# A change to a kernel

A Trainium2 kernel in Tile. Each change is traced through the code before it is run; then its result is given, and at the end why.

## The kernel

This version passes the check below. Parts that the changes do not touch are left out, as marked.

~~~python
from contextlib import ExitStack
import concourse.bass as bass
import concourse.tile as tile
from concourse import mybir
from concourse.bass import ds
from concourse.masks import make_identity
from concourse._compat import with_exitstack
F32 = mybir.dt.float32
BF16 = mybir.dt.bfloat16
I32 = mybir.dt.int32
AF = mybir.ActivationFunctionType
ALU = mybir.AluOpType
AX = mybir.AxisListType
ENG = mybir.EngineType
PSUM = bass.MemoryType.PSUM
P = 128
T = 11
U = 4
W = 64
S = 64
F = 512
D = 128
HEADS = 4
EPS = 1e-5
SLOPE = 0.2
CH = D // HEADS
# ... lines 27 to 41 left out
):
    nc = tc.nc
    N = x.shape[0]
# ... lines 45 to 47 left out
    assert E % T == 0 and E % SUP == 0 and x.shape[1] == D and H == 2 * D
    R = E // T
    NF, tail = divmod(R, P)
    sizes = [P] * NF + [tail] * (tail > 0)
    NCH = len(sizes)
    NB = -(-N // P)
    NS = -(-NB // 2)
    NA = max(N + W, NB * D)
    def grouped(most):
        made, n0 = [], 0
        while n0 < N:
            nb = min(most, (N - n0) // P)
            made.append((n0, P, nb) if nb else (n0, N - n0, 1))
            n0 += P * nb if nb else N - n0
        return made
    groups, duos = grouped(4), grouped(2)
    assert len(duos) == NS or (len(duos) == NS + 1 and duos[-2][2] == 1)
    done_at = [min(NCH, -(-(n0 + rows * nb) * NCH // N) + LATE) for n0, rows, nb in groups]
    const = ctx.enter_context(tc.tile_pool(name="const", bufs=1))
    dram = ctx.enter_context(tc.tile_pool(name="dram", bufs=1, space=bass.MemoryType.DRAM))
    edge_stack = ctx.enter_context(ExitStack())
    edge_pool = edge_stack.enter_context(tc.tile_pool(name="edges", bufs=1))
    setup = ctx.enter_context(ExitStack())
    setup_pool = setup.enter_context(tc.tile_pool(name="setup", bufs=1))
# ... lines 72 to 82 stand in the diff
    t3d = dram.tile([N + W, 2 * HEADS], F32)
    adj = dram.tile([NS, P, NB * 2 * P], BF16)
    ea_rows = edge_attr.rearrange("(r t) d -> r (t d)", t=T)
    def store(table, t, n0, rows, nb, eng=nc.sync):
        eng.dma_start(table[n0 : n0 + rows * nb].rearrange("(b p) d -> p b d", p=rows), t[:rows, :nb, :])
    def gather(to, table, index, t, K):
        nc.gpsimd.indirect_dma_start(
            out=to, out_offset=None, in_=table,
            in_offset=bass.IndirectOffsetOnAxis(ap=index[:K, t : t + 1], axis=0))
# ... lines 92 to 95 left out
    ident = const.tile([P, P], F32)
    make_identity(nc, ident)
# ... lines 98 to 103 left out
    w0i = const.tile([1, NCH], I32)
    bad = const.tile([1, 3], F32)
    slow = const.tile([1, 1], I32)
    xn = const.tile([P, NB, D], F32)
    degc = const.tile([P, 2 * NS], F32)
    def load_x(eng):
        for n0, rows, nb in groups:
            eng.dma_start(xn[:rows, n0 // P : n0 // P + nb, :],
                          x[n0 : n0 + rows * nb].rearrange("(b p) d -> p b d", p=rows))
    todo_dma = []
    def later(to, of, odd=False):
        todo_dma.append((to, of, odd))
    def flush_dma(eng):
        for to, of, odd in todo_dma:
# ... lines 118 to 123 left out
    def load(ap, shape, name, pool=const):
        t = pool.tile(shape, F32, name=name)
        later(t, ap)
        return t
# ... lines 128 to 222 left out
    def prepare_chunks(prep, pps):
# ... lines 224 to 226 left out
        ends = prep.tile([P, 2, NCH], F32, name="ends")
# ... lines 228 to 232 left out
        for k, op, res in ((0, ALU.min, w0b), (1, ALU.max, w1b)):
# ... lines 234 to 258 left out
        for (n0, rows, nb), at in zip(groups, done_at):
# ... lines 260 to 273 left out
    def transposed(pool, pps, t, rows, nb, name, G=4):
# ... lines 275 to 282 left out
    def layernorm(pool, t, to, rows, nb):
        st = pool.tile([P, 4, 6], F32, name="st")
        mv = pool.tile([P, 4, 2], F32, name="mv")
        for b in range(nb):
            nc.vector.bn_stats(st[:rows, b, :], t[:rows, b, :])
        for b in range(nb):
            nc.vector.bn_aggr(mv[:rows, b, :], st[:rows, b, :])
        yield
        rs = pool.tile([P, 4], F32, name="rs")
        nc.scalar.activation(rs[:rows, :nb], mv[:rows, :nb, 1], AF.Sqrt, bias=eps[:rows])
        yield
        nc.vector.reciprocal(rs[:rows, :nb], rs[:rows, :nb])
        for b in range(nb):
            nc.vector.tensor_scalar(to[:rows, b, :], t[:rows, b, :], mv[:rows, b, 0:1], rs[:rows, b : b + 1],
                                    op0=ALU.subtract, op1=ALU.mult)
        yield
    def update(pool, po, n0, rows, nb, plus=None, G=4):
        xb = xn[:, n0 // P : n0 // P + nb, :]
        t = pool.tile([P, G, D], F32, name="res")
        nc.vector.tensor_add(t[:rows, :nb], po[:rows, :nb], (xb if plus is None else plus)[:rows, :nb])
        yield from layernorm(pool, t, xb, rows, nb)
        return xb
# ... lines 305 to 311 left out
    def node0(agg, pool, pps, n0, rows, nb, G=4):
# ... lines 313 to 317 left out
        xb = xn[:, b0 : b0 + nb, :]
# ... lines 319 to 333 left out
        xb = yield from update(pool, po, n0, rows, nb, m, G)
# ... lines 335 to 345 left out
    def node1(acc, parts, pool, pps, n0, rows, nb):
# ... lines 347 to 356 left out
        rec = pool.tile([P, F], F32, name="rec")
# ... lines 358 to 377 left out
        xb = xn[:, b0 : b0 + nb, :]
# ... lines 379 to 387 left out
        xb = yield from update(pool, po, n0, rows, nb, m)
# ... lines 389 to 395 left out
        v = pool.tile([P, 4, D], F32, name="res")
        for b in range(nb):
            nc.vector.scalar_tensor_tensor(v[:rows, b, :], beV[:rows], degc[:rows, b0 + b : b0 + b + 1], pv[:rows, b, :],
                                           op0=ALU.mult, op1=ALU.add)
        yield
        if parts is None:
            store(t2, v, n0, rows, nb)
            vT = yield from transposed(pool, pps, v, rows, nb, "vT")
            nc.vector.tensor_copy(acc[:, 0, cols], vT[:, :n])
        else:
            to = [p[:, b0 : b0 + nb, :] for p in parts]
# ... lines 407 to 409 left out
            yield from split(to, v, v, rows, nb)
    def node2(acc, al, pool, pps, n0, rows, nb, G=4, hT=None):
# ... lines 412 to 418 left out
        nc.gpsimd.tensor_add(m[:rows, :nb], xn[:rows, b0 : b0 + nb, :], c2b[:rows].unsqueeze(1).to_broadcast([rows, nb, D]))
        yield
        po = pps.tile([P, 4, D], F32, name="na")
        for b in range(nb):
# ... lines 423 to 428 stand in the diff
            nc.tensor.matmul(ph[:rows, b, :], xT[:, b * rows : (b + 1) * rows], Wgs, start=True, stop=True)
        yield
        if keep:
            hs = acc[:, 0, n0 : n0 + nb * D].rearrange("p (b d) -> p b d", d=D)
        else:
            hs = pool.tile([P, G, HW], F32, name="hs")
        nc.scalar.copy(hs[:rows, :nb, :D], ph[:rows, :nb])
        yield
        for k in range(2):
            pr = pool.tile([P, G, D], F32, name="pr")
            nc.vector.tensor_mul(pr[:rows, :nb], hs[:rows, :nb, :D],
                                 att[:rows, k : k + 1, :].to_broadcast([rows, nb, D]))
            nc.vector.tensor_reduce(al[:rows, k, b0 : b0 + nb, :],
                                    pr[:rows, :nb].rearrange("p b (h c) -> p b h c", h=HEADS), AX.X, ALU.add)
        if keep:
            for c, of in ((slice(0, D), hs), (slice(D, HW), al[:, 0, b0 : b0 + nb, :])):
# ... lines 445 to 451 stand in the diff
        nc.vector.tensor_scalar(neg, al[:, 0], -1.0, None, op0=ALU.mult)
        lastrows = N - (NB - 1) * P
        for k, a in enumerate((al[:, 0], neg)):
            if NB > 1:
                nc.vector.tensor_reduce(ends[:, k, :], a[:, : NB - 1].rearrange("p b h -> p h b"), AX.X, ALU.max)
                nc.vector.tensor_max(ends[:lastrows, k, :], ends[:lastrows, k, :], a[:lastrows, NB - 1, :])
            else:
                nc.vector.memset(ends[:, k, :], -3.0e38)
                nc.vector.tensor_copy(ends[:lastrows, k, :], a[:lastrows, 0, :])
        pe = pps.tile([P, P], F32, name="na")
        nc.tensor.transpose(pe[: 2 * HEADS, :], ends.rearrange("p k h -> p (k h)"), ident)
        end = one.tile([2 * HEADS, 1], F32, name="end")
        nc.vector.tensor_reduce(end, pe[: 2 * HEADS, :], AX.X, ALU.max)
        pe = pps.tile([P, P], F32, name="na")
        nc.tensor.transpose(pe[:, : 2 * HEADS], end.to_broadcast([2 * HEADS, P]), ident[: 2 * HEADS, : 2 * HEADS])
        endb = one.tile([P, 2, HEADS], F32, name="endb")
        nc.vector.tensor_copy(endb.rearrange("p k h -> p (k h)"), pe[:, : 2 * HEADS])
        mid = one.tile([P, HEADS], F32, name="mid")
# ... lines 470 to 472 left out
    def shift3(acc, al, one, pool, pps):
        hn = acc[:, 2, 0 : NB * D].rearrange("p (b d) -> p b d", d=D)
        for n0, rows, nb in groups:
            nc.scalar.dma_start(hn[:rows, n0 // P : n0 // P + nb, :],
                                t3[n0 : n0 + rows * nb, 0:D].rearrange("(b p) d -> p b d", p=rows))
        endb, mid = middle(al, one, pps)
        ad = one.tile([P, NB, 2 * HEADS], F32, name="ad")
# ... lines 480 to 483 left out
        for n0, rows, nb in groups:
# ... lines 485 to 494 left out
        for n0, rows, nb in groups:
# ... lines 496 to 498 left out
            nc.vector.tensor_mul(
                m[:rows, :nb].rearrange("p b (h c) -> p b h c", h=HEADS),
                hn[:rows, b0 : b0 + nb].rearrange("p b (h c) -> p b h c", h=HEADS),
                es[:rows, b0 : b0 + nb, :].unsqueeze(3).to_broadcast([rows, nb, HEADS, D // HEADS]))
            pt = pps.tile([P, F], F32, name="na")
            for b in range(nb):
                nc.tensor.transpose(pt[:, b * rows : (b + 1) * rows], m[:rows, b, :], ident[:rows, :rows])
            nc.scalar.copy(acc[:, 1, n0 : n0 + n], pt[:, :n])
            pd = pps.tile([P, F], F32, name="na")
            for b in range(nb):
                nc.tensor.transpose(pd[:HEADS, b * rows : (b + 1) * rows], es[:rows, b0 + b, :], ident[:rows, :rows])
            nc.scalar.copy(acc[:HEADS, 0, n0 : n0 + n], pd[:HEADS, :n])
    def node3(acc, pool, pps, n0, rows, nb):
        n = rows * nb
        cols = slice(n0, n0 + n)
        rec = pool.tile([HEADS, F], F32, name="rec")
        nc.vector.reciprocal(rec[:, :n], acc[:HEADS, 0, cols])
        yield
        pr = pps.tile([P, F], F32, name="na")
        nc.tensor.matmul(pr[:, :n], sel, rec[:, :n], start=True, stop=True)
        yield
        oT = pool.tile([P, F], F32, name="oT")
        nc.vector.tensor_mul(oT[:, :n], acc[:, 1, cols], pr[:, :n])
        yield
        po = pps.tile([P, 4, D], F32, name="na")
        for b in range(nb):
            nc.tensor.transpose(po[:rows, b, :], oT[:, b * rows : (b + 1) * rows], ident)
# ... lines 526 to 532 stand in the diff
        nc.vector.tensor_mul(o[:rows, :nb], o[:rows, :nb], gb[1])
        nc.vector.tensor_add(o[:rows, :nb], o[:rows, :nb], gb[2])
# ... lines 535 to 542 stand in the diff
    def general():
        with ExitStack() as st:
            gp = st.enter_context(tc.tile_pool(name="gacc", bufs=1))
            acc = gp.tile([P, 3, NA], F32, name="gacc")
            for k in range(3):
                nc.vector.memset(acc[:, k, :], 0.0)
            load_x(nc.scalar)
            wide = gp.tile([P, F], F32, name="wide")
            nc.gpsimd.iota(wide, pattern=[[1, F]], base=0, channel_multiplier=0,
                           allow_small_or_imprecise_dtypes=True)
            src_i = gp.tile([P, NCH, T], I32, name="src_i")
            dst_i = gp.tile([P, NCH, T], I32, name="dst_i")
            chunked(src_i, src, 0)
            chunked(dst_i, dst, -1)
            row_i = gp.tile([P, NCH], I32, name="row_i")
            nc.gpsimd.iota(row_i, pattern=[[P, NCH]], base=0, channel_multiplier=1)
            nc.vector.tensor_scalar(row_i, row_i, float(R - 1), None, op0=ALU.min)
            def edges(name, rows_of):
                with tc.tile_pool(name=f"{name}s", bufs=1) as ep, \
                        tc.tile_pool(name=f"{name}sp", bufs=1, space=PSUM) as eps, \
                        tc.For_i(0, NCH, 1) as c:
                    index = ep.tile([P, T], I32, name="index")
                    nc.vector.tensor_copy(index, src_i[:, ds(c, 1), :].rearrange("p c t -> p (c t)"))
                    node = ep.tile([P, T], F32, name="node")
                    nc.vector.tensor_copy(node, dst_i[:, ds(c, 1), :].rearrange("p c t -> p (c t)"))
                    ri = ep.tile([P, 1], I32, name="ri")
                    nc.vector.tensor_copy(ri, row_i[:, ds(c, 1)])
                    sums = rows_of(ep, eps, index, node, ri)
                    for b in range(0, N, F):
# ... lines 572 to 586 left out
            def nodes(name, fn):
                with tc.tile_pool(name=f"{name}g", bufs=1) as pool, \
                        tc.tile_pool(name=f"{name}gp", bufs=2, space=PSUM) as pps:
                    for g in groups:
                        drain(fn(pool, pps, *g))
            def after0(pool, pps, n0, rows, nb):
# ... lines 593 to 596 left out
                cols = slice(n0, n0 + rows * nb)
                agg = pool.tile([P, F], F32, name="agg")
                nc.vector.tensor_copy(agg[:, : rows * nb], acc[:, 1, cols])
                nc.vector.memset(acc[:, 0:2, cols], 0.0)
                yield from node0(agg, pool, pps, n0, rows, nb)
            def rows0(ep, eps, index, node, ri):
                g = ep.tile([P, T, D], F32, name="g")
                for t in range(T):
                    gather(g[:, t, :], x, index, t, P)
                return [(0, P, [lambda t: ones, lambda t: g[:, t, :]])]
            def rows1(ep, eps, index, node, ri):
                ea = ep.tile([P, T, D], F32, name="ea")
                gather(ea.rearrange("p t d -> p (t d)"), ea_rows, ri, 0, P)
                g = ep.tile([P, T, H], F32, name="g1")
                for t in range(T):
                    gather(g[:, t, :], t1, index, t, P)
                for t in range(T):
                    pt = eps.tile([P, P], F32, name="tp")
                    nc.tensor.transpose(pt, ea[:, t, :], ident)
# ... lines 616 to 621 left out
                return [(0, P, [lambda t: g[:, t, 0:P], lambda t: g[:, t, P:H], lambda t: ea[:, t, :]])]
            def rows2(ep, eps, index, node, ri):
                g = ep.tile([P, T, D], F32, name="g")
                for t in range(T):
# ... lines 626 to 632 stand in the diff
                nc.vector.tensor_scalar(node_i, node, 0.0, None, op0=ALU.max)
                d = ep.tile([P, T, 2 * HEADS], F32, name="d3")
# ... lines 635 to 641 stand in the diff
                gh = g[:, :, :D].rearrange("p t (h c) -> p t h c", h=HEADS)
                nc.vector.tensor_mul(gh, gh, e.unsqueeze(3).to_broadcast([P, T, HEADS, D // HEADS]))
                return [(1, P, [lambda t: g[:, t, :D]]), (0, HEADS, [lambda t: e[:, t, :]])]
            edges("g0", rows0)
# ... lines 646 to 652 left out
            with tc.tile_pool(name="g3o", bufs=1) as one, tc.tile_pool(name="g3op", bufs=2, space=PSUM) as pps:
                drain(shift3(acc, al, one, one, pps))
            edges("g3", rows3)
            nodes("g3", lambda *a: node3(acc, *a))
    def fast():
        def value(c, *engines):
            return nc.values_load(w0i[0:1, c : c + 1], engines=list(engines), min_val=0, max_val=N - 1,
                                  skip_runtime_bounds_check_because="it is the least of some nodes' numbers")
        class Nodes:
            def __init__(self, fn, which, at):
                self.fn, self.left, self.now = fn, list(zip(which, at)), None
            def step(self, c, n):
                for _ in range(n):
                    if self.now is None:
                        if not self.left or self.left[0][1] > c + 1:
                            return
                        self.now = self.fn(*self.left.pop(0)[0])
# ... lines 670 to 673 left out
            def rest(self):
# ... lines 675 to 683 left out
        def onehot(ep, c, bufs=2):
            K = sizes[c]
# ... lines 686 to 694 left out
        def product(ps, parts, a, lo, hi, n):
            for k in range(lo, hi):
                b, part = divmod(k, 3)
                nc.tensor.matmul(ps[:, :n], parts[part][:, b, :], a(b)[:, :n], start=k == 0, stop=k == 3 * NB - 1)
        def dense0(stack):
            NSUP = E // SUP
            LO = 2 * NB
# ... lines 702 to 706 left out
            with tc.tile_pool(name="d0e", bufs=1) as ep:
                fi = ep.tile([1, NSUP], I32, name="fi")
                ff = ep.tile([1, NSUP], F32, name="ff")
                with nc.allow_non_contiguous_dma(reason="one element a stretch of edges"):
# ... lines 711 to 713 left out
                with tc.tile_pool(name="d0ep", bufs=1, space=PSUM) as pps:
                    pt = [pps.tile([P, F], F32, name=f"na{a}") for a in range(0, NSUP, F)]
                    for k, a in enumerate(range(0, NSUP, F)):
                        n = min(F, NSUP - a)
                        nc.tensor.matmul(pt[k][:, :n], ones[0:1, :], ff[:, a : a + n], start=True, stop=True)
                        nc.scalar.copy(firsts[:, a : a + n], pt[k][:, :n])
            with tc.tile_pool(name="d0o", bufs=1) as one, tc.tile_pool(name="d0", bufs=1) as ep, \
                    tc.tile_pool(name="d0n", bufs=1) as pool, \
                    tc.tile_pool(name="d0b", bufs=2, space=PSUM) as bps, \
                    tc.tile_pool(name="d0s", bufs=2, space=PSUM) as sps, \
                    tc.tile_pool(name="d0p", bufs=2, space=PSUM) as pps:
                eye = one.tile([P, 4, P], BF16, name="eye")
                dst_e, src_e = (v.rearrange("(e o) -> e o", o=1) for v in (dst, src))
                at1, sup, at2, slots, table, made, ohs, A = {}, {}, {}, {}, {}, {}, {}, {}
                def search(sb):
                    n = ep.tile([P, 2], F32, name="n1", bufs=2)
                    less = ep.tile([P, NSUP], F32, name="less")
                    for k in range(2):
                        nc.vector.tensor_scalar(less, firsts, nodes_of[:, 2 * sb + k : 2 * sb + k + 1], None,
                                                op0=ALU.is_lt, op1=ALU.add, accum_out=n[:, k : k + 1])
                    nc.vector.tensor_scalar(n, n, -1.0, 0.0, op0=ALU.add, op1=ALU.max)
                    at1[sb] = ep.tile([P, 2], I32, name="at1", bufs=3)
                    nc.vector.tensor_scalar(at1[sb], n, float(SUP), None, op0=ALU.mult)
                    sup[sb] = ep.tile([P, 2, SUP], I32, name="sup", bufs=2)
                    for k in range(2):
                        gather(sup[sb][:, k, :], dst_e, at1[sb], k, P)
                def find(sb):
                    n = ep.tile([P, 2], F32, name="n2", bufs=2)
                    less = ep.tile([P, NSUP], F32, name="less")
                    for k in range(2):
                        nc.vector.scalar_tensor_tensor(
                            less[:, :SUP], sup[sb][:, k, :], nodes_of[:, 2 * sb + k : 2 * sb + k + 1], ones[:, 0:1].to_broadcast([P, SUP]),
                            op0=ALU.is_lt, op1=ALU.mult, accum_out=n[:, k : k + 1])
                    nc.vector.tensor_add(n, n, at1[sb])
                    at2[sb] = ep.tile([P, 2], I32, name="at2", bufs=2)
                    nc.vector.tensor_scalar(at2[sb], n, float(E - S), None, op0=ALU.min)
                    slots[sb] = ep.tile([P, 2, 2, S], I32, name="slots", bufs=2)
                    for k in range(2):
                        for j, of in enumerate((dst_e, src_e)):
                            gather(slots[sb][:, k, j, :], of, at2[sb], k, P)
                    del at1[sb], sup[sb]
                def sort(sb):
                    d, s = slots[sb][:, :, 0, :], slots[sb][:, :, 1, :]
                    mine = ep.tile([P, 2, S], F32, name="mine")
# ... lines 758 to 760 left out
                    if 2 * sb + 2 > R0:
                        k0 = 2 * sb - R0 // 2 * 2
                        of = ep.tile([P, 2, S], I32, name="of")
                        nc.vector.tensor_tensor(of, s, mine, ALU.mult)
                        nc.sync.dma_start(slot_src[k0 : k0 + 2].rearrange("b p s -> p b s"), of)
                        none = ep.tile([P, 2, S], F32, name="none")
# ... lines 767 to 792 left out
                def make(g, j):
                    sb, i = divmod(g, STEPS)
                    if i == 0 and j == 0:
                        A[sb] = ep.tile([P, LO, P], BF16, name="A", bufs=2)
                    ps = bps.tile([P, 2, F], F32, name="pa")
# ... lines 798 to 805 left out
                parts = [xs[:, k] for k in range(3)]
# ... lines 807 to 837 left out
                for k in (0, 3):
                    nc.gpsimd.tensor_copy(eye[:, k, :], ident)
# ... lines 840 to 843 left out
                todo = Nodes(lambda n0, rows, nb: node0(aggs.pop(n0), pool, pps, n0, rows, nb, 2), duos,
                             [n0 // (2 * P) + 3 for n0, rows, nb in duos])
                side = [chain, prepare_weights(pps), prepare_chunks(one, pps)]
                def aside(n):
                    for _ in range(n):
                        while side and next(side[0], side) is side:
                            side.pop(0)
                for sb in range(NS + 1):
                    ps, terms = None, 3 * NB
                    if sb > 0:
                        ps = sps.tile([P, 2 * P], F32, name="sum")
                        n_sum = min(2 * P, NB * P - (sb - 1) * 2 * P)
                        a_sum = A[sb - 1].rearrange("p (l k) q -> p l (k q)", k=2)
                    for i in range(STEPS):
                        g = sb * STEPS + i
                        if g == 2:
                            flush_dma(nc.sync)
                            for c in range(6):
                                load_edges(c)
                        due = [(1, sort, 1), (1, turn, 1), (2, find, 2), (2, search, 3), (3, find, 3), (3, search, 4),
                               (3, sort, 2), (3, turn, 2)] if sb == 0 else [
                            (0, search, sb + 4), (0, find, sb + 3), (0, sort, sb + 2), (2, turn, sb + 2)]
                        for at, fn, of in due:
                            if at == i and of < NS:
# ... lines 868 to 870 left out
                        for j in range(QN // (2 * QI)):
                            if sb < NS:
                                make(g, j)
                            if ps is not None:
                                k, of = i * (QN // (2 * QI)) + j, STEPS * (QN // (2 * QI))
                                product(ps, parts, lambda b: a_sum[:, b, :], k * terms // of, (k + 1) * terms // of, n_sum)
# ... lines 877 to 881 left out
                        ohs.pop(g, None)
                    if sb > 0:
                        for n0, rows, nb in duo(sb - 1):
                            aggs[n0] = pool.tile([P, 2 * P], F32, name="agg", bufs=2)
                            o = n0 - (sb - 1) * 2 * P
                            nc.scalar.copy(aggs[n0][:, : rows * nb], ps[:, o : o + rows * nb])
                        del A[sb - 1]
                    if sb < NS:
                        k0, k1 = 4 * sb, min(4 * sb + 4, LO)
                        own = ep.tile([P, 4, P], BF16, name="own")
                        nc.gpsimd.tensor_add(own[:, : k1 - k0], A[sb][:, k0:k1, :], eye[:, : k1 - k0])
# ... lines 893 to 898 left out
        def dense2(parts, node, left):
            most = groups[-2][0] // P if len(groups) > 2 else NB
            Q = -(-most // 4)
            cuts = [*range(Q, most, Q), most] + [NB] * (most < NB)
            hT, A, sums = {}, {}, {}
            with tc.tile_pool(name="d2", bufs=4) as ep, tc.tile_pool(name="d2n", bufs=1) as pool, \
                    tc.tile_pool(name="d2s", bufs=4, space=PSUM) as sps, \
                    tc.tile_pool(name="d2p", bufs=2, space=PSUM) as pps:
                todo = Nodes(lambda *g: node(pool, pps, *g, 2, hT.pop(g[0])), duos, [n0 // (2 * P) + 1 for n0, rows, nb in duos])
                def load(sb):
                    for a, b in zip([0] + cuts, cuts):
                        t = ep.tile([P, b - a, 2 * P], BF16, name=f"A{b - a}", bufs=6 if b <= most else 3)
                        nc.sync.dma_start(t.rearrange("p l q -> p (l q)"), adj[sb, :, a * 2 * P : b * 2 * P])
                        for k in range(a, b):
                            A[sb, k] = t[:, k - a, :]
                def add(sb, b0, b1, also):
                    if b0 == 0:
                        load(sb)
                        sums[sb] = sps.tile([P, 2 * P], F32, name="sum")
                    n = min(2 * P, NB * P - sb * 2 * P)
                    for k in range(3 * b0, 3 * b1, 10):
                        product(sums[sb], parts, lambda b: A[sb, b], k, min(k + 10, 3 * b1), n)
                        also()
                    if b1 == NB:
                        ps = sums.pop(sb)
                        for n0, rows, nb in duo(sb):
                            hT[n0] = pool.tile([P, 2 * P], F32, name="hT", bufs=5)
                            nc.scalar.activation(hT[n0][:, : rows * nb], ps[:, n0 - sb * 2 * P : n0 - sb * 2 * P + rows * nb],
                                                 AF.Relu, bias=c1c)
# ... lines 928 to 934 left out
        def mlp(name, node, pool, pps):
            AHEAD = 5
            units = [(c, a, min(U, T - a)) for c in range(NCH) for a in range(0, T, U)]
            with tc.tile_pool(name=f"{name}e", bufs=1) as ep, \
                    tc.tile_pool(name=f"{name}ep", bufs=2, space=PSUM) as eps:
# ... lines 940 to 944 left out
                def load(i):
                    c, a, k = units[i]
                    K = sizes[c]
                    ea[i] = ep.tile([P, U, D], F32, name="ea", bufs=AHEAD + 2)
                    nc.sync.dma_start(ea[i].rearrange("p t d -> p (t d)")[:K, : k * D],
                                      ea_rows[c * P : c * P + K, a * D : (a + k) * D])
                    g[i] = ep.tile([P, U, H], F32, name="g1", bufs=AHEAD + 1)
                    if a == 0:
                        load_edges(c + 6)
                    for t in range(k):
                        gather(g[i][:K, t, :], t1, edges[c][:, 0, :], a + t, K)
                def transposes(i):
                    c, a, k = units[i]
                    K = sizes[c]
# ... lines 959 to 965 left out
                def product(i):
                    c, a, k = units[i]
                    K = sizes[c]
# ... lines 969 to 977 left out
                def sums(i):
                    c, a, k = units[i]
                    K = sizes[c]
                    if a == 0:
                        seg[c] = eps.tile([P, 3 * P], F32, name="seg")
                    ps = seg[c]
# ... lines 984 to 992 left out
                    if a + k == T:
                        sg = ep.tile([P, 3 * P], F32, name="sg", bufs=2)
# ... lines 995 to 997 left out
                def fold():
                    if summed:
                        c, sg = summed.pop(0)
# ... lines 1001 to 1008 left out
                    if added[0] < done_at[0] - 1:
                        next(weights, None)
                    todo.step(added[0], 1)
                for i in range(AHEAD):
                    load(i)
                transposes(0)
                for i in range(len(units) + 1):
                    if i + AHEAD < len(units):
                        load(i + AHEAD)
                    if i + 1 < len(units):
                        transposes(i + 1)
                    if i < len(units):
                        product(i)
                    fold()
                    if i:
                        sums(i - 1)
                while summed:
                    fold()
            return todo
        def attend(acc, al):
            M = 3 * (CH + 1)
            NP = -(-NB // 2)
            hn = acc[:, 0, 0 : NB * D].rearrange("p (b h c) -> p b h c", h=HEADS, c=CH)
            flat = acc[:, 1:3, :].rearrange("p k n -> p (k n)").bitcast(BF16)
            US = (2 * NB + NB // 2) * M
            tabs = []
# ... lines 1035 to 1041 stand in the diff
                    tc.tile_pool(name="f3r", bufs=1, space=PSUM) as rps, \
                    tc.tile_pool(name="f3p", bufs=1, space=PSUM) as pps:
                endb, mid = middle(al, one, pps)
                far = one.tile([1, HEADS], F32, name="far")
# ... lines 1046 to 1049 left out
                mids = mid.unsqueeze(1).to_broadcast([P, NB, HEADS])
                us = one.tile([P, NB, HEADS, 2], F32, name="us")
                vs = one.tile([P, NB, HEADS, 2], F32, name="vs")
                t = one.tile([P, NB, HEADS], F32, name="neg")
                bias = one.tile([P, NB, HEADS], F32, name="bias")
                nc.vector.tensor_tensor(t, al[:, 0], endb[:, 0:1, :].to_broadcast([P, NB, HEADS]), ALU.min)
# ... lines 1056 to 1059 left out
                s = one.tile([P, NB, HEADS], F32, name="neg")
# ... lines 1061 to 1064 left out
                shift = one.tile([P, max(1, NB - R0), HEADS], F32, name="shift")
                es = one.tile([P, max(1, NB - R0), HEADS], F32, name="es")
                if rest:
                    nc.vector.scalar_tensor_tensor(shift, s[:, R0:], SLOPE, s[:, R0:], op0=ALU.mult, op1=ALU.max)
                    nc.vector.tensor_add(es, al[:, 0, R0:], al[:, 1, R0:])
# ... lines 1070 to 1098 left out
                def width(of):
                    return sum(rows * nb for n0, rows, nb in of)
                def targets(k, h, n0, of):
                    to = one.tile([P, 2 * F], F32, name=f"ad{k % 2}")
                    last = None
                    for m0, rows, nb in of:
# ... lines 1105 to 1107 left out
                        for j in range(nb):
                            nc.tensor.transpose(pt[:, j * rows : (j + 1) * rows],
                                                al[:rows, 1, m0 // P + j, h : h + 1].to_broadcast([rows, P]),
                                                ident[:rows, :rows])
# ... lines 1112 to 1115 left out
                def close(h, of, s):
                    sT = []
                    for (m0, rows, nb), sums in zip(of, s):
                        sT.append(ep.tile([M, 2, F], F32, name="sT"))
                        nc.scalar.copy(sT[-1][:, 0, : rows * nb], sums[0])
                    yield 1
                    for t, (m0, rows, nb), sums in zip(sT, of, s):
                        nc.vector.tensor_copy(t[:, 1, : rows * nb], sums[1])
                    yield
                    for (m0, rows, nb), t in zip(of, sT):
                        b0 = m0 // P
                        po = pps.tile([P, 4, 2, CH + 1], F32, name="na")
# ... lines 1128 to 1132 left out
                        o = pool.tile([P, 4, 2, CH + 1], F32, name="oh")
                        nc.vector.tensor_mul(o[:rows, :nb], po[:rows, :nb],
                                             vs[:rows, b0 : b0 + nb, h, :].unsqueeze(3).to_broadcast([rows, nb, 2, CH + 1]))
                        nc.vector.tensor_add(o[:rows, :nb, 0], o[:rows, :nb, 0], o[:rows, :nb, 1])
                        rec = pool.tile([P, 4], F32, name="rec")
                        nc.vector.reciprocal(rec[:rows, :nb], o[:rows, :nb, 0, CH])
                        nc.vector.tensor_mul(hn[:rows, b0 : b0 + nb, h, :], o[:rows, :nb, 0, :CH],
# ... lines 1140 to 1172 stand in the diff
                                shift[:, b - R0].unsqueeze(1).to_broadcast([P, S, HEADS]), op0=ALU.mult, op1=ALU.add)
                            own = pool.tile([P, HW], F32, name="own")
# ... lines 1175 to 1204 stand in the diff
                    def add(self, fn):
                        self.left.append(fn)
                    def step(self, now):
                        if self.left and now >= self.due:
                            lag = next(self.left[0], self)
                            if lag is self:
                                self.left.pop(0)
                            self.due = now if lag is self else now + (lag or self.lag)
                    def rest(self):
                        while self.left:
# ... lines 1215 to 1235 stand in the diff
                    tab, minus = tabs[h % 2]
                    s = [[sps.tile([P, F], F32, name="s") for g in of] for _ in range(2)]
                    ns = -(-n // (2 * P))
                    w = n // ns
                    begun = set()
                    if k + 1 < len(steps):
                        sums.add(targets(k + 1, *steps[k + 1]))
                    if n0 == 0:
                        news.rest()
                    if n0 == units[min(1, len(units) - 1)][0] and h + 1 < HEADS:
                        news.add(tables(h + 1, groups))
                    for b in range(0, NB, 2):
                        kk = min(2, NB - b)
# ... lines 1249 to 1257 stand in the diff
                        def wide(x):
                            return x[:, :kk, :n].rearrange("p l (s q) -> p s l q", q=w)
                        bt = ep.tile([P, 2, 2 * F], BF16, name="B")
                        nc.vector.tensor_tensor(wide(bt), At[:, :ns, :kk, :w], wide(r), ALU.min)
                        ct = ep.tile([P, 2 * F], BF16, name="C")
                        nc.vector.tensor_sub(ct[:, :n].rearrange("p (s q) -> p s q", q=w), At[:, :ns, 0, :w],
                                             bt[:, 0, :n].rearrange("p (s q) -> p s q", q=w))
                        terms = [(0, tab[:, b, 0], lambda c0, c1: bt[:, 0, c0:c1])]
                        if kk == 2:
                            terms += [(0, tab[:, b + 1, 0], lambda c0, c1: bt[:, 1, c0:c1]),
                                      (1, minus[:, b // 2], lambda c0, c1: bt[:, 1, c0:c1]),
                                      (1, tab[:, b + 1, 1], lambda c0, c1: At[:, c0 // w : c1 // w, 1, :w])]
                        terms.append((1, tab[:, b, 1], lambda c0, c1: ct[:, c0:c1]))
                        for j, (to, row, rhs) in enumerate(terms):
                            row = row.rearrange("p k c -> p (k c)")
                            stop = b + 2 >= NB and all(q[0] != to for q in terms[j + 1 :])
                            for g, (m0, rows, nb) in enumerate(of):
                                c0, c1 = m0 - n0, m0 - n0 + rows * nb
# ... lines 1276 to 1287 stand in the diff
        setup.close()
        with tc.tile_pool(name="facc", bufs=1) as one:
            acc = one.tile([P, 3, NA], F32, name="acc")
            for k in range(3):
                nc.vector.memset(acc[:, k, :], 0.0)
            two, third = [acc[:, k, 0 : NB * D].bitcast(BF16).rearrange("p (b k d) -> p k b d", k=2, d=D) for k in (1, 2)]
            parts = [two[:, 0], two[:, 1], third[:, 0]]
            al = one.tile([P, 2, NB, HEADS], F32, name="al")
            nc.vector.memset(al, 0.0)
            with tc.tile_pool(name="f1n", bufs=1) as pool, tc.tile_pool(name="f1np", bufs=2, space=PSUM) as pps:
                left = mlp("f1", lambda *a: node1(acc, parts, *a), pool, pps)
                dense2(parts, lambda *a: node2(acc, al, *a), left)
# ... lines 1300 to 1333 left out
~~~

## The check

Each version is built for the chip and then run in the instruction-level simulator with its race detector on. The run must end, and the outputs must be finite and agree with the reference within bounds. A version can fail by a data race, a semaphore race, a deadlock, NaN or inf, wrong values, a read of memory that it has not written, or a refusal by the build. The simulator fills memory that was never written with NaN and refuses most reads of bytes that still belong to an earlier tile. Tile gives a tile its slot at its first write; tiles of one tag take their slots in the order in which the code first writes them, while other ready work may be reordered; a deadlock over slots is found when the kernel is built.

## Change 1, to the kernel above

~~~diff
--- before.py
+++ after.py
@@ -72,11 +72,13 @@
     by_hand = ctx.enter_context(ExitStack())
     by_hand.enter_context(tc.manual_schedule())
     HW = D + HEADS
+    HP = HW + 28
     t1 = dram.tile([N, H], F32)
     t2 = dram.tile([N, D], F32)
-    t3 = dram.tile([N, HW], F32)
-    UNITS = max(1, (len(groups) - 1) // 2)
-    rest = groups[2 * UNITS :]
+    t3 = dram.tile([N, HP], F32)
+    t4 = dram.tile([N, D], F32)
+    MATRIX = max(1, 9 * len(groups) // 13)
+    rest = groups[MATRIX:]
     R0 = rest[0][0] // P if rest else NB
     slot_src = dram.tile([max(2, 2 * NS - R0 // 2 * 2), P, S], I32)
     slot_not = dram.tile([max(2, 2 * NS - R0 // 2 * 2), P, S], F32)
@@ -423,6 +425,7 @@
             nc.tensor.matmul(po[:rows, b, :], hT[:, b * rows : (b + 1) * rows], V2s, start=True, stop=True)
         yield
         xb = yield from update(pool, po, n0, rows, nb, m, G)
+        store(t4, xb, n0, rows, nb)
         xT = yield from transposed(pool, pps, xb, rows, nb, "xT", G)
         ph = pps.tile([P, 4, D], F32, name="na")
         for b in range(nb):
@@ -445,7 +448,7 @@
                 nc.sync.dma_start(t3[n0 : n0 + n, c].rearrange("(b p) d -> p b d", p=rows), of[:rows, :nb])
         else:
             nc.vector.tensor_copy(hs[:rows, :nb, D:], al[:rows, 0, b0 : b0 + nb, :])
-            store(t3, hs, n0, rows, nb)
+            store(t3[:, :HW], hs, n0, rows, nb)
     def middle(al, one, pps):
         ends = one.tile([P, 2, HEADS], F32, name="ends")
         neg = one.tile([P, NB, HEADS], F32, name="neg")
@@ -526,7 +529,9 @@
         yield
         yield from finish3(po, pool, n0, rows, nb)
     def finish3(po, pool, n0, rows, nb):
-        o = pool.tile([P, 4, D], F32, name="o")
+        was = pool.tile([P, 4, D], F32, name="was")
+        nc.sync.dma_start(was[:rows, :nb], t4[n0 : n0 + rows * nb].rearrange("(b p) d -> p b d", p=rows))
+        o = pool.tile([P, 4, D], F32, name="o", bufs=2)
         gb = [gbc[:rows, k : k + 1, :].to_broadcast([rows, nb, D]) for k in range(3)]
         nc.vector.tensor_add(o[:rows, :nb], po[:rows, :nb], gb[0])
         yield from layernorm(pool, o, o, rows, nb)
@@ -535,8 +540,10 @@
         yield
         nc.scalar.activation(o[:rows, :nb], o[:rows, :nb], AF.Relu)
         yield
-        xb = yield from update(pool, o, n0, rows, nb)
-        store(out, xb, n0, rows, nb)
+        t = pool.tile([P, 4, D], F32, name="res")
+        nc.vector.tensor_add(t[:rows, :nb], o[:rows, :nb], was[:rows, :nb])
+        yield from layernorm(pool, t, o, rows, nb)
+        store(out, o, n0, rows, nb)
     def drain(g):
         for _ in g:
             pass
@@ -626,7 +633,7 @@
                     gather(g[:, t, :], t2, index, t, P)
                 return [(0, P, [lambda t: g[:, t, :]])]
             def rows3(ep, eps, index, node, ri):
-                g = ep.tile([P, T, HW], F32, name="g3")
+                g = ep.tile([P, T, HP], F32, name="g3")
                 for t in range(T):
                     gather(g[:, t, :], t3, index, t, P)
                 node_i = ep.tile([P, T], I32, name="node_i")
@@ -635,7 +642,7 @@
                 for t in range(T):
                     gather(d[:, t, :], t3d, node_i, t, P)
                 e = ep.tile([P, T, HEADS], F32, name="e3")
-                nc.vector.tensor_add(e, g[:, :, D:], d[:, :, :HEADS])
+                nc.vector.tensor_add(e, g[:, :, D:HW], d[:, :, :HEADS])
                 nc.vector.scalar_tensor_tensor(e, e, SLOPE, e, op0=ALU.mult, op1=ALU.max)
                 nc.vector.tensor_sub(e, e, d[:, :, HEADS:])
                 nc.scalar.activation(e, e, AF.Exp)
@@ -1035,7 +1042,7 @@
             for k in range(2):
                 of = flat[:, k * US : (k + 1) * US].rearrange("p (n k c) -> p n k c", k=3, c=CH + 1)
                 tabs.append((of[:, : 2 * NB].rearrange("p (b s) k c -> p b s k c", s=2), of[:, 2 * NB :]))
-            units = [(groups[2 * k][0], groups[2 * k : 2 * k + 2]) for k in range(UNITS)]
+            units = [(groups[k][0], groups[k : min(k + 2, MATRIX)]) for k in range(0, MATRIX, 2)]
             with tc.tile_pool(name="f3c", bufs=1) as one, tc.tile_pool(name="f3", bufs=2) as ep, \
                     tc.tile_pool(name="f3n", bufs=1) as pool, \
                     tc.tile_pool(name="f3s", bufs=6, space=PSUM) as sps, \
@@ -1140,33 +1147,49 @@
                                              rec[:rows, :nb].unsqueeze(2).to_broadcast([rows, nb, CH]))
                         if h == HEADS - 1:
                             ends.add(finish3(hn[:, b0 : b0 + nb].rearrange("p b h c -> p b (h c)"), pool, m0, rows, nb))
+                Q, BEFORE = 8, 3
+                chunks = [(g, j, q) for g, (n0, rows, nb) in enumerate(rest) for j in range(nb) for q in range(0, S, Q)]
+                rows_of, slots = {}, {}
+                def issue(i):
+                    if i < len(chunks):
+                        g, j, q = chunks[i]
+                        if q == 0:
+                            k = rest[g][0] // P + j - R0 // 2 * 2
+                            slots[g, j] = [ep.tile([P, S], dt, name=name) for dt, name in ((I32, "slot"), (F32, "none"))]
+                            for t, of in zip(slots[g, j], (slot_src, slot_not)):
+                                nc.sync.dma_start(t, of[k])
+                        rows_of[i] = ep.tile([P, Q, HP], F32, name="g3", bufs=BEFORE + 1)
+                        for t in range(Q):
+                            gather(rows_of[i][:, t, :], t3, slots[g, j][0], q + t, P)
                 def gathered():
-                    Q = 8
-                    chunks = [(g, j, q) for g, (n0, rows, nb) in enumerate(rest) for j in range(nb) for q in range(0, S, Q)]
-                    rows_of, slots = {}, {}
-                    def issue(i):
-                        if i < len(chunks):
-                            g, j, q = chunks[i]
-                            if q == 0:
-                                k = rest[g][0] // P + j - R0 // 2 * 2
-                                slots[g, j] = [ep.tile([P, S], dt, name=name) for dt, name in ((I32, "slot"), (F32, "none"))]
-                                for t, of in zip(slots[g, j], (slot_src, slot_not)):
-                                    nc.sync.dma_start(t, of[k])
-                            rows_of[i] = ep.tile([P, Q, HW], F32, name="g3", bufs=4)
-                            for t in range(Q):
-                                gather(rows_of[i][:, t, :], t3, slots[g, j][0], q + t, P)
-                    for i in range(3):
-                        issue(i)
-                    yield 8
+                    ps = go = None
+                    def add(i):
+                        x, q = rows_of.pop(i), chunks[i][2]
+                        for t in range(Q):
+                            nc.tensor.matmul(ps, ident, x[:, t, :HW], start=False, stop=q + t == S - 1)
+                    def end(i):
+                        nonlocal go
+                        g, j, q = chunks[i]
+                        if q + Q == S:
+                            n0, rows, nb = rest[g]
+                            if j == 0:
+                                go = pool.tile([P, 4, D], F32, name="go")
+                            rec = pool.tile([P, HEADS], F32, name="rec3")
+                            nc.vector.reciprocal(rec[:rows], ps[:rows, D:])
+                            nc.vector.tensor_mul(go[:rows, j].rearrange("p (h c) -> p h c", h=HEADS),
+                                                 ps[:rows, :D].rearrange("p (h c) -> p h c", h=HEADS),
+                                                 rec[:rows].unsqueeze(2).to_broadcast([rows, HEADS, CH]))
+                            if j == nb - 1:
+                                ends.add(finish3(go, pool, n0, rows, nb))
                     for i, (g, j, q) in enumerate(chunks):
-                        issue(i + 3)
                         n0, rows, nb = rest[g]
                         b = n0 // P + j
-                        x = rows_of.pop(i)
-                        e = x[:, :, D:]
+                        if i:
+                            add(i - 1)
+                        issue(i + BEFORE)
+                        x = rows_of[i]
+                        e = x[:, :, D:HW]
                         if q == 0:
-                            if j == 0:
-                                go = pool.tile([P, 4, D], F32, name="go")
                             less = pool.tile([P, S, HEADS], F32, name="less")
                             nc.vector.scalar_tensor_tensor(
                                 less, slots[g, j][1].unsqueeze(2).to_broadcast([P, S, HEADS]), 300.0,
@@ -1175,30 +1198,24 @@
                             nc.vector.tensor_mul(own[:, :D].rearrange("p (h c) -> p h c", h=HEADS), hn[:, b],
                                                  es[:, b - R0].unsqueeze(2).to_broadcast([P, HEADS, CH]))
                             nc.vector.tensor_copy(own[:, D:], es[:, b - R0])
-                            ps = rps.tile([P, HW], F32, name="sg")
-                            nc.tensor.matmul(ps, ident, own, start=True, stop=False)
-                            yield
                         nc.vector.tensor_add(e, e, al[:, 1, b].unsqueeze(1).to_broadcast([P, Q, HEADS]))
                         nc.vector.scalar_tensor_tensor(e, e, SLOPE, e, op0=ALU.mult, op1=ALU.max)
                         nc.vector.tensor_sub(e, e, less[:, q : q + Q])
                         yield
+                        if i:
+                            end(i - 1)
                         nc.scalar.activation(e, e, AF.Exp)
                         yield
+                        if q == 0:
+                            ps = rps.tile([P, HW], F32, name="sg")
+                            nc.tensor.matmul(ps, ident, own, start=True, stop=False)
                         xh = x[:, :, :D].rearrange("p t (h c) -> p t h c", h=HEADS)
                         nc.vector.tensor_mul(xh, xh, e.unsqueeze(3).to_broadcast([P, Q, HEADS, CH]))
                         yield
-                        for t in range(Q):
-                            nc.tensor.matmul(ps, ident, x[:, t, :], start=False, stop=q + t == S - 1)
+                    if chunks:
+                        add(len(chunks) - 1)
                         yield
-                        if q + Q == S:
-                            rec = pool.tile([P, HEADS], F32, name="rec3")
-                            nc.vector.reciprocal(rec[:rows], ps[:rows, D:])
-                            nc.vector.tensor_mul(go[:rows, j].rearrange("p (h c) -> p h c", h=HEADS),
-                                                 ps[:rows, :D].rearrange("p (h c) -> p h c", h=HEADS),
-                                                 rec[:rows].unsqueeze(2).to_broadcast([rows, HEADS, CH]))
-                            if j == nb - 1:
-                                ends.add(finish3(go, pool, n0, rows, nb))
-                            yield
+                        end(len(chunks) - 1)
                 class Lane:
                     def __init__(self, lag=2):
                         self.left, self.due, self.lag = [], 0, lag
@@ -1215,21 +1232,29 @@
                             self.step(self.due)
                 A, ready = {}, {}
                 steps = [(h, *u) for h in range(HEADS) for u in units]
-                work = [(n0, of, a) for h, n0, of in steps for a in range(0, NB, 2)]
+                LB = 4
+                room = xn.rearrange("p b d -> p (b d)").bitcast(BF16)
+                assert 3 * 4 * LB * 2 * P <= 2 * NB * D
+                work = [(n0, of, a) for h, n0, of in steps for a in range(0, NB, LB)]
                 def load(i):
                     if i < len(work):
                         n0, of, a = work[i]
-                        n, sb = min(2, NB - a), n0 // (2 * P)
-                        A[i] = ep.tile([P, 4, 2, 2 * P], BF16, name="A", bufs=4)
+                        n, sb = min(LB, NB - a), n0 // (2 * P)
+                        ring = slice(i % 3 * 4 * LB * 2 * P, (i % 3 + 1) * 4 * LB * 2 * P)
+                        A[i] = room[:, ring].rearrange("p (k l q) -> p k l q", k=4, l=LB)
                         for k in range(-(-width(of) // (2 * P))):
                             nc.sync.dma_start(A[i][:, k, :n].rearrange("p l q -> p (l q)"),
                                               adj[sb + k, :, a * 2 * P : (a + n) * 2 * P])
-                sums, news, ends, others = Lane(), Lane(), Lane(), Lane(1)
-                for i in range(3):
+                sums, news, ends = Lane(), Lane(), Lane()
+                for i in range(2):
                     load(i)
+                for i in range(BEFORE):
+                    issue(i)
                 drain(targets(0, *steps[0]))
                 first = [tables(0, groups[k::2], True) for k in range(2)]
-                others.add(gathered())
+                slotted, taken, gone = gathered(), 0, 0
+                parts = 3 * len(chunks)
+                every = (NB * sum(width(of) for h, n0, of in steps) - 8 * 4 * F) / max(1, parts)
                 made, i, now = 0, 0, 0
                 for k, (h, n0, of) in enumerate(steps):
                     ad, n = ready.pop(k), width(of)
@@ -1249,9 +1274,13 @@
                         while k == 0 and made < 4 * min(len(groups) + 1, b // 8 * 2 + 4):
                             next(first[made % 2], None)
                             made += 1
-                        load(i + 3)
-                        At = A.pop(i)
-                        i += 1
+                        l0 = b % LB
+                        if l0 == 0:
+                            load(i + 2)
+                            i += 1
+                        At = A[i - 1][:, :, l0 : l0 + kk]
+                        if b + kk == min(NB, b - l0 + LB):
+                            del A[i - 1]
                         r = ep.tile([P, 2, 2 * F], BF16, name="r")
                         for l in range(kk):
                             nc.scalar.activation(r[:, l, :n], ad[:, :n], AF.Relu, bias=bias[:, b + l, h : h + 1], scale=BIG)
@@ -1276,12 +1305,17 @@
                                 nc.tensor.matmul(s[to][g][:M, : c1 - c0], row, rhs(c0, c1), start=to not in begun, stop=stop)
                             begun.add(to)
                         now += 1
-                        for lane in (sums, news, ends, others):
+                        for lane in (sums, news, ends):
                             lane.step(now)
+                        gone += n * kk
+                        while taken < parts and gone - 8 * 4 * F >= taken * every:
+                            next(slotted, None)
+                            taken += 1
                     sums.rest()
                     sums.add(close(h, of, [[s[to][g][:M, : of[g][1] * of[g][2]] for to in range(2)] for g in range(len(of))]))
                     sums.due = now + 2
-                for lane in (others, sums, news, ends):
+                drain(slotted)
+                for lane in (sums, news, ends):
                     lane.rest()
         with ExitStack() as stack:
             dense0(stack)
~~~

### Trace

1. The diff in order.
 - Header: `HP = HW + 28` = 160, `t3` widens to [N, 160], `t4` [N, 128] is new, and `MATRIX`, `rest` and `R0` replace the `UNITS` split.
 - node2: `store(t4, xb, ...)` is added, and the general store goes to `t3[:, :HW]`.
 - finish3: new tile `was` from `t4`, `o` with bufs=2, own `res` tile, result in `o` instead of `xn`.
 - rows3: `g3` has width HP, and `e` comes from `D:HW`.
 - attend units: step two groups, and the last may be single.
 - gathered: split into `issue`, `add` and `end`; tags `g3`, `slot`, `none`, `go`, `rec3`, `sg`.
 - `A` moves from a pool of four to a ring of three in `xn`.
 - Lane `others` is replaced by pacing with `taken` and `gone`.

2. Sizes. The assert needs `3*4*4*256 = 12288 <= 256*NB`, so NB must be at least 48. N is not printed. With NB = 49 the groups number 13 (twelve of four blocks, one tail), MATRIX is 9, R0 is 36 and the rest has 13 blocks. The slot tables need 2*25-36 = 14 planes, and `issue` uses k = 0..12. `sort` computes `k0 = 2*sb - 36` for sb from 18, so writer and reader share one base.

3. Units are k = 0, 2, 4, 6, 8, and the last holds one group. There `n` = 512, `ns` = 2, `w` = 256; load fills planes k = 0 and 1, and reads use `At[:, :ns]`. `s` makes one tile per group and row set, at most 4 of 6 `sps` slots. Banks are 6 + 1 + 1 = 8.

4. Does the ring overwrite live data? Loads 0 and 1 come first. At i = 0 the loop loads 2; at the next l0 == 0, i = 1, it loads 3 into ring 0, after all products of work 0 are in the code. A middle trip i = 7 loads 9 into 9%3 = 0, last used by work 6. For NB = 49 the last trip has a = 48, n = 1, kk = 1, and `b + kk == min(NB, b - l0 + LB)` is 49 == 49, so the entry goes. The ring is a view of tile `xn`, so dependencies on node2's readers and the `t4` store are tracked. Ring end is 24576 bytes within 25088.

5. Who still needs `xn` after that? The old finish3 did, through `update`. The new one reads `t4`, stored in node2 after `update` for the same rows, and a DRAM tile is tracked like any other. Printed lines of attend hold no other read of `xn`; lines left out there cannot be judged.

6. `g3` slots: three issues precede the loop. Trip i runs `add(i - 1)`, then `issue(i + 3)`, the fourth slot after i-1. With bufs = 4 it reuses exactly the tile whose matmuls were just written. The last trip i = 103 issues nothing because of `if i < len(chunks)`. `slot` and `none` have two slots; block 2's are written at i = 13, when block 0's gathers (issued up to i = 4) and its `less` read (i = 0) are past.

7. `ps` turnover at i = 8: segment A adds chunk 7 with stop, segment B runs `end(7)` on the old `ps`, segment C allocates a new `sg` and starts it with `own`. One bank, one accumulation group at a time. `own` and `less` are rewritten in segment A only after their old readers.

8. Can `go` (bufs = 1) be rewritten before its finish3 reads it? Here `parts` = 312, total `gone` = 49*18432 = 903168, and `every` is about 2842. The third rest group ends in `end(95)`, the 290th call, which needs gone >= about 837797. In head 3, unit 2 ends at 827904, so this falls on the fifth tick of unit 3, tick 80 of 125. The lane `ends` takes about 17 ticks per finish3 (8 yields at lag 2). Unit 0's pair starts near ticks 32 and 49, unit 1's near 66 and 83, and `go` near 100. Unit 2's pair joins near 82, behind it. Some yields of close are left out; one or two more move this by a few ticks. The tail's write of the next `go` is in `drain(slotted)`, after tick 125. The read comes first, by some 20 ticks under this NB.

9. The final call count: 312 paced calls reach the third yield of trip 103. `drain(slotted)` then runs the last `add` and `end`, which adds a finish3, and the lanes rest afterwards. Nothing is dropped.

10. finish3 on one lane runs one generator at a time. `was` is read before the next one starts, and `o` has a second slot for the store. `layernorm(pool, t, o, ...)` reads `t`, so input and output differ. On this lane all compute operands are SBUF float32, legal for their engines.

11. The padded table. Writers: `t3[n0 : n0 + n, c]` with c = 0:128 and 128:132, and `store(t3[:, :HW], ...)`. Columns 132 to 159 have no printed writer. `gather(rows_of[i][:, t, :], t3, ...)` copies all 160 columns. Does anything compute on them? `e = x[:, :, D:HW]`, `xh` takes `:D`, the matmul takes `x[:, t, :HW]`, and rows3 uses `D:HW` and `:D`. The NaN fill is carried into SBUF and stays there. The copy is nevertheless a read of never-written DRAM. It fails if DMA sources are tested on their own; it is harmless if only consumed values matter. The Trainium skill does not say.

12. Space: the old `A` tag took 16384 bytes. `g3` grows by 8*28*4*4 = 3584, `was` and the second `o` add 2048 each, and `shift` and `es` add little. The net falls in attend.

13. Weighing: ring, slot, PSUM and lane orders close under the NB assumed. The riskiest new access is the gather of 28 unwritten columns per row; the line that keeps them from results is `x[:, t, :HW]`, with `e` cut at HW. Second is the thin order on `go`. The forecast is a pass, with a never-written read as the main alternative.

Verdict before the run: it passes the check (chance of passing: 60 in 100).

### Result

The version produced NaN or inf.

~~~text
NonfiniteError: t3_70 has 3584 nan elements, 17.5% of the runs that the gather moves
~~~

## Trying a fix

Step 11 found this: columns 132 to 159 of `t3` are never written. The message's 3584 is 128 rows times those 28 columns, and 17.5% is 28/160. Both gathers of `t3` must move only HW columns; the destination sets the run, as for `dst_e`, and the padded pitch stays.

~~~diff
--- before.py
+++ after.py
@@ -636,5 +636,5 @@
                 g = ep.tile([P, T, HP], F32, name="g3")
                 for t in range(T):
-                    gather(g[:, t, :], t3, index, t, P)
+                    gather(g[:, t, :HW], t3, index, t, P)
                 node_i = ep.tile([P, T], I32, name="node_i")
                 nc.vector.tensor_scalar(node_i, node, 0.0, None, op0=ALU.max)
@@ -1161,5 +1161,5 @@
                         rows_of[i] = ep.tile([P, Q, HP], F32, name="g3", bufs=BEFORE + 1)
                         for t in range(Q):
-                            gather(rows_of[i][:, t, :], t3, slots[g, j][0], q + t, P)
+                            gather(rows_of[i][:, t, :HW], t3, slots[g, j][0], q + t, P)
                 def gathered():
                     ps = go = None
~~~

Each run becomes 132 written elements from a row start at pitch 160, and the later reads `D:HW`, `:D` and `:HW` stay inside it. No space or ordering is added. The risk is a run shorter than the table's row: the printed gathers show equal or longer runs only. The thin order on `go` and left-out lines could still hide a second fault. Chance of passing: 79 in 100.

The patched version passed the check.

The run confirms that without the padding columns in the gathers the check passes; the patched version was not run on a chip. The patch cures the fault and adds no order. It gives up moving whole 160-wide rows but keeps the pitch. "Both gathers of `t3` must move only HW columns" is too strong: filling columns 132 to 159 beforehand would also do. The hunk in `rows3` is not proven alone.

## Why change 1 failed

The check decides the case: memory never written holds NaN, and a read of memory that the version has not written fails. The message shows the test made on all that a gather moves, not on what later lines use.

Before the change `t3` was HW wide and its stores filled the same HW columns, so a gather of a whole row met only written elements.

A chip would only have copied stale padding, since no printed line computes on it.

The trace in hindsight. Step 11 reached the exact place and left the decision open between two readings of the check; step 13 then leaned on `x[:, t, :HW]`, as if only consumed values count. The check's text lists a read of unwritten memory apart from wrong values and does not ask that the bytes reach an output. A DMA's source is read whether or not anything uses the copy. With `HP = HW + 28` against stores that stop at `HW`, that was enough to forecast a failure before the run. Step 13's alternative, a never-written read, named the right fault, but under another of the check's headings than the NaN reported.

The thin order on `go` in step 8 is not what the message reports, and the patched version passes with it unchanged.

To carry over. When a change pads the rows of a DRAM table, compare the columns that every store writes with the columns that each gather moves. Under this checker an unwritten pad column fails at the gather, even if every later slice drops it.
